# A change to a kernel

A Trainium2 kernel in raw Bass. Each change is traced through the code before it is run; then its result is given, and at the end why.

## The inputs

From the reference program:

~~~python
kernel_name = 'mk_gnn_resnorm_d1_gnn_r32_854637'
_drawn_inputs = setup_inputs
def setup_inputs(seed: int=0):
    np.random.seed(seed)
    _w = jnp.asarray
    def _rec_inputs():
        import jax
        import jax.numpy as jnp
        _gk = jax.random.key(seed)
        x = -0.000202 + 1 * jax.random.normal(jax.random.fold_in(_gk, 1), (50000, 128), jnp.float32)
        src = jax.random.randint(jax.random.fold_in(_gk, 2), (25000,), 0, 50000, jnp.int32)
        dst = jax.random.randint(jax.random.fold_in(_gk, 3), (25000,), 0, 50000, jnp.int32)
        _o = jnp.argsort(dst, stable=True)
        src = src[_o]
        dst = dst[_o]
        edge_attr_128 = -5.16925e-05 + 1.00005 * jax.random.normal(jax.random.fold_in(_gk, 11), (25000, 128), jnp.float32)
        return (x, src, dst, edge_attr_128)
    x, src, dst, edge_attr_128 = _rec_inputs()
    def _L0_gnn_setup():
        import jax, jax.numpy as jnp
        import numpy as np
        N_NODES = 50000
        N_EDGES = 25000
        D = 128
        key = jax.random.key(seed)
        ks = jax.random.split(key, 6)
        node_feat = jax.random.normal(ks[0], (N_NODES, D), dtype=jnp.float32)
        edge_index = jax.random.randint(ks[1], (2, N_EDGES), 0, N_NODES, dtype=jnp.int64)
        edge_attr = jax.random.normal(ks[2], (N_EDGES, D), dtype=jnp.float32)
        W1 = jax.random.normal(ks[3], (D, 2 * D), dtype=jnp.float32) * (1.0 / np.sqrt(D))
        b1 = jnp.zeros((2 * D,), dtype=jnp.float32)
        W2 = jax.random.normal(ks[4], (2 * D, D), dtype=jnp.float32) * (1.0 / np.sqrt(2 * D))
        b2 = jnp.zeros((D,), dtype=jnp.float32)
        return {'node_feat': node_feat, 'edge_index': edge_index, 'edge_attr': edge_attr, 'W1': W1, 'b1': b1, 'W2': W2, 'b2': b2}
    _L0_gnn_all = _L0_gnn_setup()
    _L0_gnn_in = {k: v for k, v in _L0_gnn_all.items() if k in ('W1', 'b1', 'W2', 'b2')}
    del _L0_gnn_all
    return {'x': x, 'src': src, 'dst': dst, 'edge_attr_128': edge_attr_128, 'L0_gnn_W1': _L0_gnn_in['W1'], 'L0_gnn_b1': _L0_gnn_in['b1'], 'L0_gnn_W2': _L0_gnn_in['W2'], 'L0_gnn_b2': _L0_gnn_in['b2']}
def setup_inputs(seed=0):
    import zlib
    import numpy as np
    out = dict(_drawn_inputs(seed))
    spreads = {'L0_gnn_b1': (0.0, 0.1), 'L0_gnn_b2': (0.0, 0.1)}
    factors = {}
    for name, (base, spread) in spreads.items():
        noise = np.random.default_rng([zlib.crc32(name.encode()), seed]).standard_normal(out[name].shape)
        drawn = base * np.exp(spread * noise) if base else spread * noise
        out[name] = jnp.asarray(drawn.astype(out[name].dtype))
    for name, factor in factors.items():
        out[name] = (out[name] * factor).astype(out[name].dtype)
    return out
~~~

## The kernel

This version passes the check below. Parts that the changes do not touch are left out, as marked.

~~~python
import concourse.bass as bass
from concourse import mybir
from contextlib import ExitStack
FP32 = mybir.dt.float32
FP32R = mybir.dt.float32r
INT32 = mybir.dt.int32
ALU = mybir.AluOpType
ACT = mybir.ActivationFunctionType
AX_X = mybir.AxisListType.X
LN_EPS = 1e-5
T = 4
G = 128 * T
P0 = [0, 44, 86, 128]
# ... lines 14 to 22 stand in the diff
    base = c["LAST_BASE"] if g == c["GROUPS"] - 1 else g * G
    return dram[bass.ds(base, G), :].rearrange("(p t) d -> p t d", t=T)
def window_starts(nc, g, c):
    _, starts = nc.values_load_multi_w_load_instructions(
        c["starts_row"][0:1, bass.ds(g, 1), 0:K].rearrange("a g k -> a (g k)"), engines=(mybir.EngineType.SP,),
        min_val=0, max_val=c["LAST_WINDOW"])
    return starts
def start_x(sp, x, g, slot, c):
    sp.dma_start(c["x_sb"][:, slot, :, :], rows(x, g, c)).then_inc(c["x_loaded"][slot], 16)
# ... lines 32 to 37 stand in the diff
    GROUPS, LAST_BASE, LAST_WINDOW, HC = c["GROUPS"], c["LAST_BASE"], c["LAST_WINDOW"], c["HC"]
    assert ROWS * ROW == edges and max(ROWS, GROUPS) <= 128
# ... lines 40 to 57 stand in the diff
    window_start = sb("window_start", [GROUPS, K])
    window_start_i = sb("window_start_i", [GROUPS, K], INT32)
    window = sb("window", [GROUPS, K, EW, 2])
    window_dst = sb("window_dst", [GROUPS, K, EW])
# ... lines 62 to 126 stand in the diff
            def link(ins):
                chain[0] += 1
                ins.then_inc(vec, 1)
# ... lines 130 to 199 stand in the diff
    ident, eps_col, b2_sb, node_in_range = c["ident"], c["eps_col"], c["b2_sb"], c["node_in_range"]
    w1_sb, b1_sb, w2_sb = c["w1_sb"], c["b1_sb"], c["w2_sb"]
# ... lines 202 to 211 stand in the diff
    z = sb("z", [128, ZB, T, D])
    y = sb("y", [128, YB, T, D])
    stats = sb("stats", [128, SB, T, 6])
    mean_var = sb("mean_var", [128, SB, T, 2])
# ... lines 216 to 227 stand in the diff
    h1_ready = sem("h1_ready")
    h2_summed = sem("h2_summed")
    h2_ready = sem("h2_ready")
    z_ready = sem("z_ready")
    stats_ready = sem("stats_ready")
    var_ready = sem("var_ready")
    std_ready = sem("std_ready")
# ... lines 235 to 240 stand in the diff
        @block.sync
        def _(sp):
            def load_x(g):
                if g >= XB:
                    sp.wait_ge(z_ready, g - XB + 1)
                start_x(sp, x, g, g % XB, c)
            def load_ea(g):
                starts = window_starts(nc, g, c)
                if g >= EB:
# ... lines 250 to 259 stand in the diff
                    load_x(g + 2)
            for g in range(GROUPS):
                if inside(g + X_AHEAD):
                    load_x(g + X_AHEAD)
                if inside(g + EA_AHEAD):
# ... lines 265 to 291 stand in the diff
                nc.vector.tensor_tensor(pre_msg[:, g % EB, :, :], pre_msg[:, g % EB, :, :], x_src[:, g % EB, :, :],
                                        ALU.add).then_inc(sum_ready, 1)
            def low_part(g):
                dve.wait_ge(msg_hi_ready, g + 1)
                nc.vector.scalar_tensor_tensor(msg_lo[:, g % EB, :, :], pre_msg[:, g % EB, :, :], 0.0,
                                               msg_hi[:, g % EB, :, :].bitcast(FP32), ALU.max, ALU.subtract).then_inc(msg_lo_ready, 1)
            def add_bias(g):
                dve.wait_ge(h2_summed, g + 1)
                nc.vector.tensor_tensor(h2[:, g % 2, :, :], h2_ps[g % 2][:, :, :], b2_sb[:, :, :].to_broadcast([128, T, D]),
                                        ALU.add).then_inc(h2_ready, 1)
            def add_x(g):
                if g >= ZB:
                    dve.wait_ge(y_ready, g - ZB + 1)
                dve.wait_ge(h2_ready, g + 1)
                nc.vector.scalar_tensor_tensor(z[:, g % ZB, :, :], h2[:, g % 2, :, :], 0.0, x_sb[:, g % XB, :, :],
                                               ALU.max, ALU.add).then_inc(z_ready, 1)
            def statistics(g):
                dve.wait_ge(z_ready, g + 1)
                for t in range(T):
                    last = nc.vector.bn_stats(stats[:, g % SB, t, :], z[:, g % ZB, t, :])
                last.then_inc(stats_ready, 1)
            def aggregate(g):
                dve.wait_ge(stats_ready, g + 1)
                for t in range(T):
                    last = nc.vector.bn_aggr(mean_var[:, g % SB, t, :], stats[:, g % SB, t, :])
                last.then_inc(var_ready, 1)
            def reciprocal(g):
                dve.wait_ge(std_ready, g + 1)
                nc.vector.reciprocal(rstd[:, g % SB, :], std[:, g % SB, :]).then_inc(rstd_ready, 1)
            def shifts(g):
# ... lines 322 to 335 stand in the diff
                add_x(g)
                if inside(g - 2):
                    reciprocal(g - 2)
                statistics(g)
# ... lines 340 to 352 stand in the diff
                act.wait_ge(sum_ready, g + 1)
                nc.scalar.activation(msg_hi[:, g % EB, :, :], pre_msg[:, g % EB, :, :], ACT.Relu).then_inc(msg_hi_ready, 1)
            def copy_hT(g):
                act.wait_ge(hT_summed, g + 1)
                nc.scalar.activation(hT[:, :, :], hT_ps[:, :, :], ACT.Copy).then_inc(hT_copied, 1)
            def hidden(g):
                for h in range(HC):
                    act.wait_ge(h1_summed, g * HC + h + 1)
                    nc.scalar.activation(h1T[:, h, :, :], h1T_ps[h][:, :, :], ACT.Relu, bias=b1_sb[:, h:h + 1]).then_inc(h1_ready, 1)
            def deviation(g):
                act.wait_ge(var_ready, g + 1)
                nc.scalar.activation(std[:, g % SB, :], mean_var[:, g % SB, :, 1], ACT.Sqrt, bias=eps_col[:, :]).then_inc(std_ready, 1)
            def normalize(g, t):
                if t == 0:
                    act.wait_ge(shift_ready, g + 1)
                    if g >= YB:
# ... lines 369 to 378 stand in the diff
                if inside(g + 1):
                    copy_hT(g + 1)
                for t in range(T):
                    if inside(g - 3):
                        last = normalize(g - 3, t)
                    if t == 1 and inside(g + 2):
# ... lines 385 to 396 stand in the diff
                pe.wait_ge(x_loaded[g % XB], (g // XB + 1) * 16)
                for t in range(T):
                    nc.tensor.matmul(hT_ps[:, t, :], x_sb[:, g % XB, t, :], ident[:, :], is_transpose=True,
                                     start=(t == 0), stop=False, skip_group_check=True)
                pe.wait_ge(sel_ready, g + 1)
                pe.wait_ge(msg_lo_ready, g + 1)
                for k in range(K):
                    p0, p1 = P0[k], P0[k + 1]
                    cols = sel[:, g % EB, k, :].rearrange("p (t q) -> p t q", t=T)[:, :, 0:p1 - p0]
                    for part in (msg_hi, msg_lo):
# ... lines 407 to 412 stand in the diff
                for h in range(HC):
                    nc.tensor.matmul(h1T_ps[h][:, :, :], w1_sb[:, h * 128:(h + 1) * 128], hT[:, :, :],
                                     start=True, stop=True).then_inc(h1_summed, 1)
                if inside(g + 1):
# ... lines 417 to 422 stand in the diff
                        last = nc.tensor.matmul(h2_ps[g % 2][:, t, :], h1T[:, h, t, :], w2_sb[:, h, :],
                                                start=(h == 0 and t == 0), stop=(h == HC - 1), skip_group_check=True)
                last.then_inc(h2_summed, 1)
def general_path(nc, x, pairs, edge_attr, out, h_dram, c, sb, sem):
    nodes, D = x.shape
    edges = edge_attr.shape[0]
    HC = c["w2_sb"].shape[1]
    ET = 125
    NT = 125
    EDGE_TILES, NODE_TILES = edges // ET, nodes // NT
    assert EDGE_TILES * ET == edges and NODE_TILES * NT == nodes
    SKIP = float(1 << 20)
    src_dst = sb("g_src_dst", [ET, 2], INT32)
# ... lines 436 to 438 left out
    ea = sb("g_ea", [ET, D])
    xsrc = sb("g_xsrc", [ET, D])
    pre_msg = sb("g_pre_msg", [ET, D])
    msg = sb("g_msg", [ET, D])
    pool_mark = sb("g_pool_mark", [1, 2])
    before = sb("g_before", [ET, ET])
# ... lines 445 to 448 left out
    target = sb("g_target", [ET, 1], INT32)
    h_old = sb("g_h_old", [ET, D])
    h_new = sb("g_h_new", [ET, D])
    x_sb = sb("g_x", [NT, D])
    h_sb = sb("g_h", [NT, D])
    hT = sb("g_hT", [D, NT])
    h1T = sb("g_h1T", [128, HC, NT])
    h2 = sb("g_h2", [NT, D])
    z = sb("g_z", [NT, D])
    stats = sb("g_stats", [NT, 6])
    mean_var = sb("g_mean_var", [NT, 2])
    std = sb("g_std", [NT, 1])
    rstd = sb("g_rstd", [NT, 1])
# ... lines 462 to 466 left out
    xsrc_loaded = sem("g_xsrc_loaded")
    h_old_loaded = sem("g_h_old_loaded")
    dst_f_ready = sem("g_dst_f_ready")
# ... lines 470 to 484 left out
    h1_ready = sem("g_h1_ready")
    h2_summed = sem("g_h2_summed")
    h2_ready = sem("g_h2_ready")
# ... lines 488 to 492 left out
    y_ready = sem("g_y_ready")
    stored = sem("g_stored")
    dst_row_ps, msg_ps = c["prep_ps"]
    hT_ps, (h1_ps, h2_ps) = c["hT_ps"], c["h1T_ps"]
    with nc.Block() as block:
# ... lines 498 to 546 left out
        def _(dve):
# ... lines 548 to 570 left out
            with dve.Fori(0, NODE_TILES) as i:
# ... lines 572 to 574 left out
                nc.vector.tensor_tensor(h2[:, :], h2_ps[0:NT, 0, :], c["b2_sb"][0:NT, 0, :], ALU.add).then_inc(h2_ready, 1)
                dve.wait_ge(h2_ready, n)
                nc.vector.scalar_tensor_tensor(z[:, :], h2[:, :], 0.0, x_sb[:, :], ALU.max, ALU.add).then_inc(z_ready, 1)
                dve.wait_ge(z_ready, n)
                nc.vector.bn_stats(stats[:, :], z[:, :]).then_inc(stats_ready, 1)
                dve.wait_ge(stats_ready, n)
                nc.vector.memset(rstd[:, :], 0.0)
                nc.vector.bn_aggr(mean_var[:, :], stats[:, :]).then_inc(var_ready, 1)
                dve.wait_ge(std_ready, n)
                nc.vector.reciprocal(rstd[:, :], std[:, :]).then_inc(rstd_ready, 1)
                dve.wait_ge(rstd_ready, n)
                nc.vector.tensor_scalar(y[:, :], z[:, :], mean_var[:, 0:1], rstd[:, 0:1], ALU.subtract, ALU.mult).then_inc(y_ready, 1)
        @block.scalar
        def _(act):
            with act.Fori(0, NODE_TILES) as i:
                n = i + 1
                act.wait_ge(hT_ready, n)
                nc.scalar.activation(hT[:, :], hT_ps[:, 0, 0:NT], ACT.Copy).then_inc(hT_copied, 1)
# ... lines 593 to 595 left out
                last.then_inc(h1_ready, 1)
                act.wait_ge(var_ready, n)
                nc.scalar.activation(std[:, :], mean_var[:, 1:2], ACT.Sqrt, bias=c["eps_col"][0:NT, :]).then_inc(std_ready, 1)
        @block.tensor
        def _(pe):
            with pe.Fori(0, EDGE_TILES) as i:
                n = i + 1
                pe.wait_ge(dst_f_ready, n)
                nc.tensor.matmul(dst_row_ps[0:ET, 0:ET], dst_col_f[:, 0:1].to_broadcast([ET, ET]), c["ident"][0:ET, 0:ET],
                                 start=True, stop=True).then_inc(dst_row_ready, 1)
                pe.wait_ge(same_ready, n)
                pe.wait_ge(msg_ready, n)
                nc.tensor.matmul(msg_ps[0:ET, 0:D], same[:, :], msg[:, :], start=True, stop=True).then_inc(msg_summed, 1)
            with pe.Fori(0, NODE_TILES) as i:
                n = i + 1
                pe.wait_ge(tile_loaded, n * 32)
                nc.tensor.transpose(hT_ps[:, 0, 0:NT], h_sb[:, :], c["ident"][0:NT, 0:NT]).then_inc(hT_ready, 1)
                pe.wait_ge(hT_copied, n)
                for k in range(HC):
                    last = nc.tensor.matmul(h1_ps[:, k, 0:NT], c["w1_sb"][:, k * 128:(k + 1) * 128], hT[:, :], start=True, stop=True)
                last.then_inc(h1_summed, 1)
                pe.wait_ge(h1_ready, n)
                for k in range(HC):
                    last = nc.tensor.matmul(h2_ps[0:NT, 0, :], h1T[:, k, :], c["w2_sb"][:, k, :], start=(k == 0), stop=(k == HC - 1))
                last.then_inc(h2_summed, 1)
def gnn_resnorm_kernel(nc, x, dst, pairs, edge_attr, w1, b1, w2, b2, out, h_dram):
    nodes, D = x.shape
    edges = edge_attr.shape[0]
    hidden = w1.shape[1]
    HC = hidden // 128
    GROUPS = -(-nodes // G)
    assert D == 128 and HC * 128 == hidden
    ctx = ExitStack()
    with ctx:
        def sb(name, shape, dt=FP32):
            return ctx.enter_context(nc.sbuf_tensor(name, shape, dt))
        def pb(name, shape, dt=FP32):
            return ctx.enter_context(nc.psum_tensor(name, shape, dt))
        def sem(name):
            return ctx.enter_context(nc.semaphore(name))
        c = dict(
            GROUPS=GROUPS, LAST_BASE=nodes - G, LAST_WINDOW=edges - EW, HC=HC,
            ident=sb("ident", [128, 128]),
            eps_col=sb("eps_col", [128, 1]),
            w1_sb=sb("w1_sb", [128, hidden]),
            b1_sb=sb("b1_sb", [128, HC]),
            w2_sb=sb("w2_sb", [128, HC, D]),
            b2_sb=sb("b2_sb", [128, 1, D]),
            node_in_range=sb("node_in_range", [128, 1, T * WP]),
            src_of=sb("src_of", [128, GROUPS, K], INT32),
            dst_of=sb("dst_of", [128, GROUPS, K]),
# ... lines 647 to 652 stand in the diff
            hT_ps=pb("hT_ps", [128, T, 128]),
            h1T_ps=[pb(f"h1T_ps{h}", [128, T, 128]) for h in range(HC)],
            h2_ps=[pb(f"h2_ps{i}", [128, T, D]) for i in range(2)],
            prep_ps=[pb(f"prep_ps{i}", [128, 512]) for i in range(2)],
        )
        prepare(nc, x, edge_attr, dst, pairs, w1, b1, w2, b2, c, sb, sem)
        windows_fail = nc.values_load(c["general"][0:1, 0:1], min_val=0, max_val=128)
        with nc.If(windows_fail == 0):
            main_path(nc, x, edge_attr, out, c, sb, sem)
        with nc.Else():
            general_path(nc, x, pairs, edge_attr, out, h_dram, c, sb, sem)
def kernel(**inputs):
# ... lines 665 to 669 left out
    laid = {
        "x": inputs["x"],
        "dst": inputs["dst"],
        "pairs": _np.stack([inputs["src"], inputs["dst"]], axis=1),
# ... lines 674 to 690 left out
~~~

## The check

Each version is built for the chip and then run in the instruction-level simulator with its race detector on. The run must end, and the outputs must be finite and agree with the reference within bounds. A version can fail by a data race, a semaphore race, a deadlock, NaN or inf, wrong values, a read of memory that it has not written, or a refusal by the build. The simulator fills memory that was never written with NaN and refuses most reads of bytes that still belong to an earlier tile.

## Change 1, to the kernel above

~~~diff
--- before.py
+++ after.py
@@ -14,9 +14,12 @@
 K = len(P0) - 1
 WP = max(P0[k + 1] - P0[k] for k in range(K))
 EW = 128
-ROWS = 100
+ROWS = 125
+FAR = float(1 << 20)
 EB, XB, ZB, YB, SB = 6, 6, 6, 4, 4
 X_FIRST, X_AHEAD = 3, 5
+SEL_FIRST = 1
+WARM_UP, WARM_UP_MAIN = 3, 2
 GATHER_AHEAD = 3
 EA_FIRST, EA_AHEAD = 1, 5
 def rows(dram, g, c):
@@ -32,6 +35,18 @@
 def start_edge_attr(sp, edge_attr, starts, slot, c):
     for k in range(K):
         sp.dma_start(c["pre_msg"][:, slot, k, :], edge_attr[bass.ds(starts[k], EW), :]).then_inc(c["ea_loaded"][slot], 16)
+def start_gather(nc, x, g, k, c):
+    nc.gpsimd.indirect_dma_start(
+        out=c["x_src"][:, g % EB, k, :], out_offset=None, in_=x,
+        in_offset=bass.IndirectOffsetOnAxis(ap=c["src_of"][:, g, k:k + 1], axis=0)).then_inc(c["xsrc_loaded"][g % EB], 16)
+def select(nc, g, c):
+    nc.vector.tensor_tensor(c["sel"][:, g % EB, :, :], c["node_in_range"][:, :, :].to_broadcast([128, K, T * WP]),
+                            c["dst_of"][:, g:g + 1, :].rearrange("p a k -> p k a").to_broadcast([128, K, T * WP]),
+                            ALU.is_equal).then_inc(c["sel_ready"], 1)
+def keep_warm(nc, times, c):
+    out = c["prep_ps"][0][:, 0:2 * 128]
+    for _ in range(times):
+        nc.tensor.matmul(out, c["w1_sb"][:, 0:128], c["w2_sb"][:, :, :].rearrange("p h n -> p (h n)"), start=True, stop=True)
 def prepare(nc, x, edge_attr, dst, pairs, w1, b1, w2, b2, c, sb, sem):
     edges, = dst.shape
     ROW = edges // ROWS
@@ -40,18 +55,25 @@
     ident, eps_col, b2_sb, node_in_range = c["ident"], c["eps_col"], c["b2_sb"], c["node_in_range"]
     prep_ps = c["prep_ps"]
     window_ps = [c["h2_ps"][0], c["h2_ps"][1], c["h1T_ps"][0]]
+    found_ps = [prep_ps[0][0:GROUPS, 0:ROW + 1], prep_ps[1][0:GROUPS, 0:ROW + 1],
+                prep_ps[0][0:GROUPS, 256:256 + ROW + 1], prep_ps[1][0:GROUPS, 256:256 + ROW + 1]]
+    sums_ps = c["h1T_ps"][1].rearrange("p t n -> p (t n)")[0:1, 0:2]
+    starts_ps = c["h1T_ps"][1].rearrange("p t n -> p (t n)")[0:1, 2:2 + K * GROUPS]
     ones_col = sb("ones_col", [128, 1])
+    last_window = sb("last_window", [GROUPS, 1])
+    row_of = sb("row_of", [ROWS, 1])
+    lowest = sb("lowest", [ROWS, 1])
+    highest = sb("highest", [ROWS, 1])
+    first_of = sb("first_of", [ROWS, 1])
+    next_of = sb("next_of", [ROWS, 1])
     dst_rows = sb("dst_rows", [ROWS, ROW], INT32)
     dst_next = sb("dst_next", [ROWS, 1], INT32)
-    dst_rows_f = sb("dst_rows_f", [ROWS, ROW + 1])
-    last_col = sb("last_col", [ROWS, 1])
+    dst_rows_f = sb("dst_rows_f", [ROWS, ROW + 2])
     unsorted = sb("unsorted", [ROWS, ROW])
+    node_row = sb("node_row", [ROWS, K + 1, GROUPS])
+    row_before = sb("row_before", [ROWS, K + 1, GROUPS])
+    row_holds = sb("row_holds", [ROWS, K + 1, GROUPS])
     range_node = sb("range_node", [GROUPS, K + 1])
-    before = sb("before", [GROUPS, K + 1, ROW])
-    row_count = sb("row_count", [GROUPS, K + 1])
-    row_index = sb("row_index", [GROUPS, K + 1], INT32)
-    row_first = sb("row_first", [GROUPS, K + 1])
-    found_row = sb("found_row", [GROUPS, K + 1, ROW])
     before_in_row = sb("before_in_row", [GROUPS, K + 1, ROW])
     in_row = sb("in_row", [GROUPS, K + 1])
     edge_start = sb("edge_start", [GROUPS, K + 1])
@@ -62,65 +84,66 @@
     too_many = sb("too_many", [GROUPS, K])
     violations = sb("violations", [128, 2])
     general_f = sb("general_f", [1, 1])
+    table_mark = sb("table_mark", [128, 1])
     dst_loaded = sem("dst_loaded")
     next_loaded = sem("next_loaded")
     weights_loaded = sem("weights_loaded")
     pool_consts = sem("pool_consts")
     ident_ready = sem("ident_ready")
     vec = sem("vec")
-    last_col_ready = sem("last_col_ready")
-    last_of_rows = sem("last_of_rows")
     eps_ready = sem("eps_ready")
-    table_mark = sb("table_mark", [128, 1])
-    row_index_ready = sem("row_index_ready")
-    row_found = [sem(f"row_found{k}") for k in range(K + 1)]
+    dst_f_ready = sem("dst_f_ready")
+    row_of_ready = sem("row_of_ready")
+    row_holds_ready = sem("row_holds_ready")
+    row_found = sem("row_found")
+    start_ready = sem("start_ready")
     starts_ready = sem("starts_ready")
+    starts_summed = sem("starts_summed")
+    starts_row_ready = sem("starts_row_ready")
     window_loaded = [sem(f"window_loaded{k}") for k in range(K)]
     window_dst_ready = sem("window_dst_ready")
-    window_T_ready = sem("window_T_ready")
+    src_T_ready = sem("src_T_ready")
+    dst_T_ready = sem("dst_T_ready")
+    src_of_ready = sem("src_of_ready")
     flags_ready = sem("flags_ready")
     flags_summed = sem("flags_summed")
-    starts_row_ready = sem("starts_row_ready")
     with nc.Block() as block:
         @block.sync
         def _(sp):
             sp.dma_start(dst_rows[:, :], dst.rearrange("(r e) -> r e", e=ROW)).then_inc(dst_loaded, 16)
-            sp.dma_start(dst_next[0:ROWS - 1, :], bass.AP(dst.tensor, ROW, [[ROW, ROWS - 1], [1, 1]]),
-                         allow_slow_non_contiguous=True).then_inc(next_loaded, 16)
-            sp.dma_start(dst_next[ROWS - 1:ROWS, :], dst[edges - 1:edges].rearrange("(a e) -> a e", a=1)).then_inc(next_loaded, 16)
             sp.dma_start(c["w1_sb"][:, :], w1).then_inc(weights_loaded, 16)
             sp.dma_start(c["w2_sb"][:, :, :], w2.rearrange("(c p) n -> p c n", p=128)).then_inc(weights_loaded, 16)
             for h in range(HC):
                 sp.dma_start(c["b1_sb"][:, h:h + 1], b1[h * 128:(h + 1) * 128].rearrange("(p a) -> p a", a=1)).then_inc(weights_loaded, 16)
             sp.dma_start(b2_sb[:, 0, :], b2.rearrange("(a n) -> a n", a=1).to_broadcast([128, b2.shape[0]])).then_inc(weights_loaded, 16)
-            sp.wait_ge(weights_loaded, 16 * (3 + HC))
-            sp.wait_ge(next_loaded, 32)
             for g in range(X_FIRST):
                 start_x(sp, x, g, g, c)
             sp.wait_ge(starts_row_ready, 1)
             for g in range(EA_FIRST):
                 start_edge_attr(sp, edge_attr, window_starts(nc, g, c), g, c)
+            sp.wait_ge(weights_loaded, 16 * (3 + HC))
         @block.gpsimd
         def _(pool):
-            for k in range(K + 1):
-                nc.gpsimd.iota(range_node[:, k:k + 1], pattern=[[0, 1]], base=0, channel_multiplier=G,
-                               allow_small_or_imprecise_dtypes=True).then_inc(pool_consts, 1)
+            nc.gpsimd.iota(row_of[:, :], pattern=[[0, 1]], base=0, channel_multiplier=1,
+                           allow_small_or_imprecise_dtypes=True).then_inc(pool_consts, 1)
+            nc.gpsimd.iota(node_row[:, :, :], pattern=[[0, K + 1], [G, GROUPS]], base=0, channel_multiplier=0,
+                           allow_small_or_imprecise_dtypes=True).then_inc(pool_consts, 1)
+            nc.gpsimd.iota(range_node[:, :], pattern=[[0, K + 1]], base=0, channel_multiplier=G,
+                           allow_small_or_imprecise_dtypes=True).then_inc(pool_consts, 1)
             nc.gpsimd.memset(ident[:, :], 0.0).then_inc(pool_consts, 1)
-            pool.wait_ge(pool_consts, K + 2)
+            pool.wait_ge(pool_consts, 4)
             nc.gpsimd.affine_select(out=ident[:, :], in_=ident[:, :], compare_op=ALU.not_equal, fill=1.0,
                                     base=0, pattern=[[-1, 128]], channel_multiplier=1).then_inc(ident_ready, 1)
             nc.gpsimd.iota(node_in_range[:, 0, :].rearrange("p (t q) -> p t q", t=T), pattern=[[1, T], [T, WP]], base=0,
                            channel_multiplier=0, allow_small_or_imprecise_dtypes=True).then_inc(pool_consts, 1)
-            pool.wait_ge(row_index_ready, 1)
-            for k in range(K + 1):
-                nc.gpsimd.indirect_dma_start(
-                    out=found_row[:, k, :], out_offset=None, in_=dst.rearrange("(r e) -> r e", e=ROW),
-                    in_offset=bass.IndirectOffsetOnAxis(ap=row_index[:, k:k + 1], axis=0)).then_inc(row_found[k], 16)
-            pool.wait_ge(starts_ready, 1)
             for k in range(K):
+                pool.wait_ge(start_ready, k + 1)
                 nc.gpsimd.indirect_dma_start(
                     out=window[:, k, :, :].rearrange("g e a -> g (e a)"), out_offset=None, in_=pairs,
                     in_offset=bass.IndirectOffsetOnAxis(ap=window_start_i[:, k:k + 1], axis=0)).then_inc(window_loaded[k], 16)
+            for k in range(K):
+                pool.wait_ge(src_of_ready, k + 1)
+                start_gather(nc, x, 0, k, c)
         @block.vector
         def _(dve):
             chain = [0]
@@ -130,70 +153,108 @@
                 dve.wait_ge(vec, chain[0])
             nc.vector.memset(eps_col[:, :], LN_EPS).then_inc(eps_ready, 1)
             nc.vector.memset(ones_col[:, :], 1.0)
-            dve.wait_ge(pool_consts, K + 1)
+            nc.vector.memset(violations[:, :], 0.0)
+            nc.vector.memset(last_window[:, :], float(LAST_WINDOW))
+            dve.wait_ge(pool_consts, 1)
+            nc.vector.tensor_scalar(lowest[:, :], row_of[:, :], FAR, -1.0, ALU.mult, ALU.add)
+            nc.vector.tensor_scalar(highest[:, :], row_of[:, :], -(ROWS - 1.5), FAR, ALU.add, ALU.mult)
+            nc.vector.tensor_scalar(dst_rows_f[:, 0:1], row_of[:, :], float(ROW), None, ALU.mult).then_inc(row_of_ready, 1)
+            dve.wait_ge(pool_consts, 2)
+            for k in range(K + 1):
+                nc.vector.tensor_scalar(node_row[:, k, :], node_row[:, k, :], float(LAST_BASE), float(T * P0[k]), ALU.min, ALU.add)
+            dve.wait_ge(pool_consts, 3)
             for k in range(K + 1):
                 last = nc.vector.tensor_scalar(range_node[:, k:k + 1], range_node[:, k:k + 1], float(LAST_BASE), float(T * P0[k]),
                                                ALU.min, ALU.add)
             link(last)
             dve.wait_ge(dst_loaded, 16)
-            nc.vector.tensor_copy(last_col[:, :], dst_rows[:, ROW - 1:ROW]).then_inc(last_col_ready, 1)
-            dve.wait_ge(last_of_rows, 1)
+            nc.vector.tensor_tensor(first_of[:, :], dst_rows[:, 0:1], lowest[:, :], ALU.min)
+            dve.wait_ge(next_loaded, 32)
+            link(nc.vector.tensor_tensor(next_of[:, :], dst_next[:, :], highest[:, :], ALU.max))
+            for ks in (slice(0, 1), slice(1, K + 1)):
+                link(nc.vector.tensor_scalar(row_before[:, ks, :], node_row[:, ks, :], first_of[:, 0:1], None, ALU.is_gt))
+                for k in range(K + 1)[ks]:
+                    nc.vector.scalar_tensor_tensor(row_holds[:, k, :], node_row[:, k, :], next_of[:, 0:1], row_before[:, k, :],
+                                                   ALU.is_le, ALU.mult).then_inc(row_holds_ready, 1)
             for k in range(K + 1):
-                last = nc.vector.tensor_scalar(before[:, k, 0:ROWS], prep_ps[0][0:GROUPS, 0:ROWS], range_node[:, k:k + 1], None,
-                                               ALU.is_lt, ALU.add, accum_out=row_count[:, k:k + 1])
+                dve.wait_ge(row_found, k + 1)
+                link(nc.vector.tensor_scalar(before_in_row[:, k, :], found_ps[k][:, 1:ROW + 1], range_node[:, k:k + 1], None,
+                                             ALU.is_lt, ALU.add, accum_out=in_row[:, k:k + 1]))
+                if k < K:
+                    nc.vector.scalar_tensor_tensor(window_start_i[:, k:k + 1], found_ps[k][:, 0:1], in_row[:, k:k + 1],
+                                                   last_window[:, :], ALU.add, ALU.min).then_inc(start_ready, 1)
+                last = nc.vector.tensor_tensor(edge_start[:, k:k + 1], found_ps[k][:, 0:1], in_row[:, k:k + 1], ALU.add)
+                if k == K - 1:
+                    link(last)
+                    nc.vector.tensor_scalar(window_start[:, :], edge_start[:, 0:K], float(LAST_WINDOW), None,
+                                            ALU.min).then_inc(starts_ready, 1)
             link(last)
-            nc.vector.tensor_scalar(row_index[:, :], row_count[:, :], float(ROWS - 1), None, ALU.min).then_inc(row_index_ready, 1)
-            link(nc.vector.tensor_scalar(row_first[:, :], row_count[:, :], float(ROWS - 1), float(ROW), ALU.min, ALU.mult))
-            nc.vector.memset(violations[:, :], 0.0)
-            nc.vector.tensor_copy(dst_rows_f[:, 0:ROW], dst_rows[:, :])
-            dve.wait_ge(next_loaded, 32)
-            link(nc.vector.tensor_copy(dst_rows_f[:, ROW:ROW + 1], dst_next[:, :]))
-            link(nc.vector.tensor_tensor(unsorted[:, :], dst_rows_f[:, 0:ROW], dst_rows_f[:, 1:ROW + 1], ALU.is_gt))
-            link(nc.vector.reduce_max(violations[0:ROWS, 0:1], unsorted[:, :], AX_X))
-            for k in range(K + 1):
-                dve.wait_ge(row_found[k], 16)
-                last = nc.vector.tensor_scalar(before_in_row[:, k, :], found_row[:, k, :], range_node[:, k:k + 1], None,
-                                               ALU.is_lt, ALU.add, accum_out=in_row[:, k:k + 1])
-            link(last)
-            link(nc.vector.tensor_tensor(edge_start[:, :], row_first[:, :], in_row[:, :], ALU.add))
-            nc.vector.tensor_scalar(window_start_i[:, :], edge_start[:, 0:K], float(LAST_WINDOW), None, ALU.min).then_inc(starts_ready, 1)
-            link(nc.vector.tensor_scalar(window_start[:, :], edge_start[:, 0:K], float(LAST_WINDOW), None, ALU.min))
             link(nc.vector.tensor_tensor(too_many[:, :], edge_start[:, 1:K + 1], window_start[:, :], ALU.subtract))
             link(nc.vector.tensor_scalar(too_many[:, :], too_many[:, :], float(EW), None, ALU.is_gt))
-            nc.vector.reduce_max(violations[0:GROUPS, 1:2], too_many[:, :], AX_X).then_inc(flags_ready, 1)
-            dve.wait_ge(flags_summed, 1)
+            nc.vector.reduce_max(violations[0:GROUPS, 1:2], too_many[:, :], AX_X)
+            dve.wait_ge(starts_summed, 1)
             nc.vector.tensor_copy(c["starts_row"][:, :, 0:K].rearrange("a g k -> a k g"),
-                                  prep_ps[1][0:1, 2:2 + K * GROUPS].rearrange("a (k g) -> a k g", k=K)).then_inc(starts_row_ready, 1)
-            link(nc.vector.reduce_max(general_f[:, :], prep_ps[1][0:1, 0:2], AX_X))
-            nc.vector.tensor_copy(c["general"][:, :], general_f[:, :])
-            for k in range(K):
+                                  starts_ps.rearrange("a (k g) -> a k g", k=K)).then_inc(starts_row_ready, 1)
+            def window_nodes(k):
                 dve.wait_ge(window_loaded[k], 16)
                 nc.vector.tensor_scalar(window_dst[:, k, :], window[:, k, :, 1], range_node[:, k:k + 1], None,
                                         ALU.subtract).then_inc(window_dst_ready, 1)
-            for k in range(K):
-                dve.wait_ge(window_T_ready, k + 1)
-                nc.vector.tensor_copy(c["src_of"][:, :, k], window_ps[k][:, 0, 0:GROUPS])
-                nc.vector.tensor_copy(c["dst_of"][:, :, k], window_ps[k][:, 1, 0:GROUPS])
+            def source_nodes(k):
+                dve.wait_ge(src_T_ready, k + 1)
+                nc.vector.tensor_copy(c["src_of"][:, :, k], window_ps[k][:, 0, 0:GROUPS]).then_inc(src_of_ready, 1)
+            def target_nodes(k):
+                dve.wait_ge(dst_T_ready, k + 1)
+                return nc.vector.tensor_copy(c["dst_of"][:, :, k], window_ps[k][:, 1, 0:GROUPS])
+            window_nodes(0)
+            source_nodes(0)
+            dve.wait_ge(dst_f_ready, 1)
+            link(nc.vector.tensor_copy(dst_rows_f[:, ROW + 1:ROW + 2], dst_next[:, :]))
+            link(nc.vector.tensor_tensor(unsorted[:, :], dst_rows_f[:, 1:ROW + 1], dst_rows_f[:, 2:ROW + 2], ALU.is_gt))
+            window_nodes(1)
+            source_nodes(1)
+            nc.vector.reduce_max(violations[0:ROWS, 0:1], unsorted[:, :], AX_X).then_inc(flags_ready, 1)
+            target_nodes(0)
+            window_nodes(2)
+            source_nodes(2)
+            target_nodes(1)
+            link(target_nodes(2))
+            dve.wait_ge(flags_summed, 1)
+            link(nc.vector.reduce_max(general_f[:, :], sums_ps, AX_X))
+            nc.vector.tensor_copy(c["general"][:, :], general_f[:, :])
+            dve.wait_ge(pool_consts, 5)
+            for g in range(SEL_FIRST):
+                select(nc, g, c)
         @block.scalar
         def _(act):
+            act.dma_start(dst_next[0:ROWS - 1, :], bass.AP(dst.tensor, ROW, [[ROW, ROWS - 1], [1, 1]]),
+                          allow_slow_non_contiguous=True).then_inc(next_loaded, 16)
+            act.dma_start(dst_next[ROWS - 1:ROWS, :], dst[edges - 1:edges].rearrange("(a e) -> a e", a=1)).then_inc(next_loaded, 16)
             act.wait_ge(eps_ready, 1)
             nc.scalar.activation(table_mark[:, :], eps_col[:, :], ACT.Sqrt)
+            act.wait_ge(dst_loaded, 16)
+            nc.scalar.activation(dst_rows_f[:, 1:ROW + 1], dst_rows[:, :], ACT.Copy).then_inc(dst_f_ready, 1)
         @block.tensor
         def _(pe):
+            pe.wait_ge(dst_f_ready, 1)
+            pe.wait_ge(row_of_ready, 1)
+            for k in range(K + 1):
+                pe.wait_ge(row_holds_ready, k + 1)
+                nc.tensor.matmul(found_ps[k], row_holds[:, k, :], dst_rows_f[:, 0:ROW + 1], start=True, stop=True).then_inc(row_found, 1)
             pe.wait_ge(ident_ready, 1)
-            pe.wait_ge(last_col_ready, 1)
-            nc.tensor.matmul(prep_ps[0][0:GROUPS, 0:ROWS], last_col[:, :].to_broadcast([ROWS, GROUPS]),
-                             ident[0:ROWS, 0:ROWS], start=True, stop=True).then_inc(last_of_rows, 1)
+            pe.wait_ge(starts_ready, 1)
+            for k in range(K):
+                last = nc.tensor.matmul(starts_ps[:, k * GROUPS:(k + 1) * GROUPS], window_start[:, k:k + 1],
+                                        ident[0:GROUPS, 0:GROUPS], start=True, stop=True)
+            last.then_inc(starts_summed, 1)
+            for k in range(K):
+                pe.wait_ge(window_loaded[k], 16)
+                nc.tensor.transpose(window_ps[k][:, 0, 0:GROUPS], window[:, k, :, 0], ident[0:GROUPS, 0:GROUPS]).then_inc(src_T_ready, 1)
+                pe.wait_ge(window_dst_ready, k + 1)
+                nc.tensor.transpose(window_ps[k][:, 1, 0:GROUPS], window_dst[:, k, :], ident[0:GROUPS, 0:GROUPS]).then_inc(dst_T_ready, 1)
             pe.wait_ge(flags_ready, 1)
-            nc.tensor.matmul(prep_ps[1][0:1, 0:2], ones_col[:, :], violations[:, :], start=True, stop=True)
-            for k in range(K):
-                last = nc.tensor.matmul(prep_ps[1][0:1, 2 + k * GROUPS:2 + (k + 1) * GROUPS], window_start[:, k:k + 1],
-                                        ident[0:GROUPS, 0:GROUPS], start=True, stop=True)
-            last.then_inc(flags_summed, 1)
-            for k in range(K):
-                pe.wait_ge(window_dst_ready, k + 1)
-                nc.tensor.transpose(window_ps[k][:, 0, 0:GROUPS], window[:, k, :, 0], ident[0:GROUPS, 0:GROUPS])
-                nc.tensor.transpose(window_ps[k][:, 1, 0:GROUPS], window_dst[:, k, :], ident[0:GROUPS, 0:GROUPS]).then_inc(window_T_ready, 1)
+            nc.tensor.matmul(sums_ps, ones_col[:, :], violations[:, :], start=True, stop=True).then_inc(flags_summed, 1)
+            pe.wait_ge(weights_loaded, 16 * (3 + HC))
+            keep_warm(nc, WARM_UP, c)
 def main_path(nc, x, edge_attr, out, c, sb, sem):
     D = x.shape[1]
     GROUPS, LAST_BASE, LAST_WINDOW, HC = c["GROUPS"], c["LAST_BASE"], c["LAST_WINDOW"], c["HC"]
@@ -202,10 +263,9 @@
     src_of, dst_of = c["src_of"], c["dst_of"]
     hT_ps, h1T_ps, h2_ps = c["hT_ps"], c["h1T_ps"], c["h2_ps"]
     x_sb, pre_msg, x_loaded, ea_loaded = c["x_sb"], c["pre_msg"], c["x_loaded"], c["ea_loaded"]
-    x_src = sb("x_src", [128, EB, K, D])
+    x_src, sel = c["x_src"], c["sel"]
     msg_hi = sb("msg_hi", [128, EB, K, D], FP32R)
     msg_lo = sb("msg_lo", [128, EB, K, D], FP32R)
-    sel = sb("sel", [128, EB, K, T * WP], FP32R)
     hT = sb("hT", [128, T, 128])
     h1T = sb("h1T", [128, HC, T, 128])
     h2 = sb("h2", [128, 2, T, D])
@@ -216,12 +276,11 @@
     std = sb("std", [128, SB, T])
     rstd = sb("rstd", [128, SB, T])
     shift = sb("shift", [128, SB, T])
-    xsrc_loaded = [sem(f"xsrc_loaded{u}") for u in range(EB)]
+    xsrc_loaded, sel_ready = c["xsrc_loaded"], c["sel_ready"]
     out_stored = [sem(f"out_stored{u}") for u in range(YB)]
     sum_ready = sem("sum_ready")
     msg_hi_ready = sem("msg_hi_ready")
     msg_lo_ready = sem("msg_lo_ready")
-    sel_ready = sem("sel_ready")
     hT_summed = sem("hT_summed")
     hT_copied = sem("hT_copied")
     h1_summed = sem("h1_summed")
@@ -235,6 +294,21 @@
     rstd_ready = sem("rstd_ready")
     shift_ready = sem("shift_ready")
     y_ready = sem("y_ready")
+    y_pool_ready = sem("y_pool_ready")
+    last_h2_summed = sem("last_h2_summed")
+    last_h2_ready = sem("last_h2_ready")
+    last_z_ready = sem("last_z_ready")
+    last_stats_ready = sem("last_stats_ready")
+    last_var_ready = sem("last_var_ready")
+    last_std_ready = sem("last_std_ready")
+    last_rstd_ready = sem("last_rstd_ready")
+    last_shift_ready = sem("last_shift_ready")
+    last_y_ready = sem("last_y_ready")
+    last_y_dve_ready = sem("last_y_dve_ready")
+    last_stored = sem("last_stored")
+    LAST = GROUPS - 1
+    HALVES = [(0, 1), (2, 3)]
+    DONE = LAST * G - LAST_BASE
     def inside(g):
         return 0 <= g < GROUPS
     with nc.Block() as block:
@@ -250,10 +324,15 @@
                     sp.wait_ge(msg_lo_ready, g - EB + 1)
                 start_edge_attr(sp, edge_attr, starts, g % EB, c)
             def store(g):
-                sp.wait_ge(y_ready, g + 1)
-                if g == GROUPS - 1:
-                    sp.wait_ge(out_stored[(g - 1) % YB], 16 * ((g - 1) // YB + 1))
+                if g < LAST - 2:
+                    sp.wait_ge(y_ready, g + 1)
+                else:
+                    sp.wait_ge(y_pool_ready, g - (LAST - 2) + 1)
                 sp.dma_start(rows(out, g, c), y[:, g % YB, :, :]).then_inc(out_stored[g % YB], 16)
+            def store_last(a):
+                t0, t1 = HALVES[a][0], HALVES[a][1] + 1
+                sp.dma_start(out[LAST_BASE + DONE:LAST_BASE + G, :].rearrange("(p t) d -> p t d", t=T)[:, t0:t1, :],
+                             y[DONE // T:128, LAST % YB, t0:t1, :]).then_inc(last_stored, 16)
             for g in range(EA_FIRST, EA_AHEAD):
                 load_ea(g)
                 if X_FIRST <= g + 2 < X_AHEAD:
@@ -265,27 +344,34 @@
                     load_ea(g + EA_AHEAD)
                 if inside(g - 4):
                     store(g - 4)
-            for g in range(GROUPS - 4, GROUPS):
+            for g in range(GROUPS - 4, LAST):
                 store(g)
+            sp.wait_ge(last_y_ready, 2)
+            store_last(0)
+            sp.wait_ge(last_y_ready, 3)
+            sp.wait_ge(last_y_dve_ready, 1)
+            store_last(1)
             for slot in range(YB):
-                sp.wait_ge(out_stored[slot], 16 * len(range(slot, GROUPS, YB)))
+                sp.wait_ge(out_stored[slot], 16 * len(range(slot, LAST, YB)))
+            sp.wait_ge(last_stored, 16 * len(HALVES))
         @block.gpsimd
         def _(pool):
-            for g in range(GROUPS):
+            for g in range(1, GROUPS):
                 if g == GATHER_AHEAD - 1:
                     pool.wait_ge(sum_ready, 1)
                 if g >= GATHER_AHEAD:
                     pool.wait_ge(hT_copied, g - GATHER_AHEAD + 1)
                 for k in range(K):
-                    nc.gpsimd.indirect_dma_start(
-                        out=x_src[:, g % EB, k, :], out_offset=None, in_=x,
-                        in_offset=bass.IndirectOffsetOnAxis(ap=src_of[:, g, k:k + 1], axis=0)).then_inc(xsrc_loaded[g % EB], 16)
+                    start_gather(nc, x, g, k, c)
+            for g in (LAST - 2, LAST - 1):
+                pool.wait_ge(shift_ready, g + 1)
+                pool.wait_ge(out_stored[g % YB], (g // YB) * 16)
+                for t in range(T):
+                    last = nc.gpsimd.tensor_scalar(y[:, g % YB, t, :], z[:, g % ZB, t, :], rstd[:, g % SB, t:t + 1],
+                                                   shift[:, g % SB, t:t + 1], ALU.mult, ALU.add)
+                last.then_inc(y_pool_ready, 1)
         @block.vector
         def _(dve):
-            def select(g):
-                nc.vector.tensor_tensor(sel[:, g % EB, :, :], node_in_range[:, :, :].to_broadcast([128, K, T * WP]),
-                                        dst_of[:, g:g + 1, :].rearrange("p a k -> p k a").to_broadcast([128, K, T * WP]),
-                                        ALU.is_equal).then_inc(sel_ready, 1)
             def add_edge_attr(g):
                 dve.wait_ge(ea_loaded[g % EB], (g // EB + 1) * (16 * K))
                 dve.wait_ge(xsrc_loaded[g % EB], (g // EB + 1) * (16 * K))
@@ -322,14 +408,38 @@
                 dve.wait_ge(rstd_ready, g + 1)
                 nc.vector.scalar_tensor_tensor(shift[:, g % SB, :], mean_var[:, g % SB, :, 0], -1.0, rstd[:, g % SB, :],
                                                ALU.mult, ALU.mult).then_inc(shift_ready, 1)
-            for g in range(3):
-                select(g)
+            def last_half(a):
+                t0, t1 = HALVES[a][0], HALVES[a][1] + 1
+                dve.wait_ge(last_h2_summed, t1)
+                nc.vector.tensor_tensor(h2[:, LAST % 2, t0:t1, :], h2_ps[LAST % 2][:, t0:t1, :],
+                                        b2_sb[:, :, :].to_broadcast([128, t1 - t0, D]), ALU.add).then_inc(last_h2_ready, 1)
+                dve.wait_ge(last_h2_ready, a + 1)
+                nc.vector.scalar_tensor_tensor(z[:, LAST % ZB, t0:t1, :], h2[:, LAST % 2, t0:t1, :], 0.0,
+                                               x_sb[:, LAST % XB, t0:t1, :], ALU.max, ALU.add).then_inc(last_z_ready, 1)
+            def last_variance(a):
+                dve.wait_ge(last_z_ready, a + 1)
+                for t in HALVES[a]:
+                    last = nc.vector.bn_stats(stats[:, LAST % SB, t, :], z[:, LAST % ZB, t, :])
+                last.then_inc(last_stats_ready, 1)
+                dve.wait_ge(last_stats_ready, a + 1)
+                for t in HALVES[a]:
+                    last = nc.vector.bn_aggr(mean_var[:, LAST % SB, t, :], stats[:, LAST % SB, t, :])
+                last.then_inc(last_var_ready, 1)
+            def last_shift(a):
+                t0, t1 = HALVES[a][0], HALVES[a][1] + 1
+                dve.wait_ge(last_std_ready, a + 1)
+                nc.vector.reciprocal(rstd[:, LAST % SB, t0:t1], std[:, LAST % SB, t0:t1]).then_inc(last_rstd_ready, 1)
+                dve.wait_ge(last_rstd_ready, a + 1)
+                nc.vector.scalar_tensor_tensor(shift[:, LAST % SB, t0:t1], mean_var[:, LAST % SB, t0:t1, 0], -1.0,
+                                               rstd[:, LAST % SB, t0:t1], ALU.mult, ALU.mult).then_inc(last_shift_ready, 1)
+            for g in range(SEL_FIRST, 3):
+                select(nc, g, c)
             add_edge_attr(0)
+            low_part(0)
             add_edge_attr(1)
-            low_part(0)
+            low_part(1)
             add_edge_attr(2)
-            low_part(1)
-            for g in range(GROUPS):
+            for g in range(LAST):
                 add_bias(g)
                 if inside(g + 2):
                     low_part(g + 2)
@@ -340,13 +450,25 @@
                 if inside(g - 2):
                     shifts(g - 2)
                 if inside(g + 3):
-                    select(g + 3)
+                    select(nc, g + 3, c)
                 aggregate(g)
                 if inside(g + 3):
                     add_edge_attr(g + 3)
-            for g in (GROUPS - 2, GROUPS - 1):
-                reciprocal(g)
-                shifts(g)
+            reciprocal(LAST - 2)
+            shifts(LAST - 2)
+            dve.wait_ge(y_ready, LAST - ZB + 1)
+            last_half(0)
+            reciprocal(LAST - 1)
+            shifts(LAST - 1)
+            last_variance(0)
+            last_half(1)
+            last_shift(0)
+            last_variance(1)
+            last_shift(1)
+            dve.wait_ge(last_shift_ready, 2)
+            dve.wait_ge(out_stored[LAST % YB], (LAST // YB) * 16)
+            nc.vector.tensor_scalar(y[:, LAST % YB, T - 1, :], z[:, LAST % ZB, T - 1, :], rstd[:, LAST % SB, T - 1:T],
+                                    shift[:, LAST % SB, T - 1:T], ALU.mult, ALU.add).then_inc(last_y_dve_ready, 1)
         @block.scalar
         def _(act):
             def high_part(g):
@@ -369,10 +491,18 @@
                         act.wait_ge(out_stored[g % YB], (g // YB) * 16)
                 return nc.scalar.activation(y[:, g % YB, t, :], z[:, g % ZB, t, :], ACT.Identity,
                                             bias=shift[:, g % SB, t:t + 1], scale=rstd[:, g % SB, t:t + 1])
+            def last_deviation(a):
+                t0, t1 = HALVES[a][0], HALVES[a][1] + 1
+                act.wait_ge(last_var_ready, a + 1)
+                nc.scalar.activation(std[:, LAST % SB, t0:t1], mean_var[:, LAST % SB, t0:t1, 1], ACT.Sqrt,
+                                     bias=eps_col[:, :]).then_inc(last_std_ready, 1)
+            def last_normalize(t):
+                nc.scalar.activation(y[:, LAST % YB, t, :], z[:, LAST % ZB, t, :], ACT.Identity,
+                                     bias=shift[:, LAST % SB, t:t + 1], scale=rstd[:, LAST % SB, t:t + 1]).then_inc(last_y_ready, 1)
             high_part(0)
+            copy_hT(0)
             high_part(1)
-            copy_hT(0)
-            for g in range(GROUPS):
+            for g in range(LAST):
                 hidden(g)
                 if inside(g - 2):
                     deviation(g - 2)
@@ -385,12 +515,21 @@
                         high_part(g + 2)
                 if inside(g - 3):
                     last.then_inc(y_ready, 1)
-            deviation(GROUPS - 2)
-            deviation(GROUPS - 1)
-            for g in range(GROUPS - 3, GROUPS):
-                for t in range(T):
-                    last = normalize(g, t)
-                last.then_inc(y_ready, 1)
+            deviation(LAST - 2)
+            hidden(LAST)
+            for t in range(T):
+                if t == 2:
+                    deviation(LAST - 1)
+                last = normalize(LAST - 3, t)
+            last.then_inc(y_ready, 1)
+            last_deviation(0)
+            act.wait_ge(last_shift_ready, 1)
+            act.wait_ge(out_stored[LAST % YB], (LAST // YB) * 16)
+            last_normalize(0)
+            last_normalize(1)
+            last_deviation(1)
+            act.wait_ge(last_shift_ready, 2)
+            last_normalize(2)
         @block.tensor
         def _(pe):
             def sum_hT(g):
@@ -407,6 +546,7 @@
                         last = nc.tensor.matmul(hT_ps[:, :, p0:p1], part[:, g % EB, k, :], cols,
                                                 start=False, stop=(k == K - 1), skip_group_check=True)
                 last.then_inc(hT_summed, 1)
+            keep_warm(nc, WARM_UP_MAIN, c)
             sum_hT(0)
             for g in range(GROUPS):
                 pe.wait_ge(hT_copied, g + 1)
@@ -417,6 +557,14 @@
                     sum_hT(g + 1)
                 if inside(g - 2):
                     pe.wait_ge(h2_ready, g - 1)
+                if g == LAST:
+                    pe.wait_ge(h1_ready, GROUPS * HC)
+                    for t in range(T):
+                        for h in range(HC):
+                            last = nc.tensor.matmul(h2_ps[g % 2][:, t, :], h1T[:, h, t, :], w2_sb[:, h, :],
+                                                    start=(h == 0 and t == 0), stop=(h == HC - 1), skip_group_check=True)
+                        last.then_inc(last_h2_summed, 1)
+                    break
                 for h in range(HC):
                     pe.wait_ge(h1_ready, g * HC + h + 1)
                     for t in range(T):
@@ -647,6 +795,10 @@
             starts_row=sb("starts_row", [1, GROUPS, 4], INT32),
             general=sb("general", [1, 1], INT32),
             pre_msg=sb("pre_msg", [128, EB, K, D]),
+            x_src=sb("x_src", [128, EB, K, D]),
+            sel=sb("sel", [128, EB, K, T * WP], FP32R),
+            sel_ready=sem("sel_ready"),
+            xsrc_loaded=[sem(f"xsrc_loaded{u}") for u in range(EB)],
             x_sb=sb("x_sb", [128, XB, T, D]),
             ea_loaded=[sem(f"ea_loaded{u}") for u in range(EB)],
             x_loaded=[sem(f"x_loaded{u}") for u in range(XB)],
~~~

### Trace

1. Hunks in order.
- Constants: `ROWS` 100 to 125, so `ROW` = 25000/125 = 200; new `FAR`, `SEL_FIRST`, warm-up counts.
- Helpers `start_gather`, `select`, `keep_warm` (matmul into `prep_ps[0][:, 0:256]`).
- `prepare` buffers: `found_ps[0..3]` in the two `prep_ps` banks, `sums_ps` and `starts_ps` in `h1T_ps[1]`, `dst_rows_f` [125, 202], `node_row`, `row_before`, `row_holds` [125, 4, 98].
- `prepare` streams: the row search moves from a gather to PE matmuls; the `dst_next` DMAs move to ACT; `window_T_ready` splits into `src_T_ready` and `dst_T_ready`; group 0's gathers and select move here.
- `main_path`: `x_src`, `sel`, `xsrc_loaded`, `sel_ready` come from `c`; Pool normalizes groups LAST-2 and LAST-1; group LAST runs in halves under `last_*` semaphores.
- Kernel body: allocates the four moved objects.

2. Constants. K = 3, WP = 44, GROUPS = 98, LAST = 97, LAST_BASE = 49488, DONE = 49664 - 49488 = 176, DONE // T = 44. `found_ps[0]`, `[1]` cover columns 0:201 and `[2]`, `[3]` columns 256:457, all under 512. `starts_ps` covers 2:296. Every region fits its 2 KiB bank.

3. Pool constants. Increments: `row_of` 1, `node_row` 2, `range_node` 3, `ident` memset 4, `node_in_range` 5. DVE waits for 1, 2, 3 and 5 before the matching reads; Pool waits for 4 before `affine_select`. The counts match.

4. DVE head. `lowest`, `highest` and the in-place `node_row` updates precede `link(last)` on `range_node`; `first_of` precedes `link` on `next_of`; `row_before` is linked before `row_holds` reads it. `dst_rows_f[:, 0:1]` is covered by `row_of_ready`, columns 1:201 by `dst_f_ready`; PE waits on both. `row_holds` is first < node <= next, with row 0's first forced to -1 and row 124's next forced to 524288, so sorted `dst` selects exactly one row. Values stay below 2^24 except `lowest`, which only enters a min.

5. `found_ps` banks. `found_ps[0]` and `found_ps[2]` share the bank of `prep_ps[0]`, both on partitions 0:98. PE loop:
`pe.wait_ge(row_holds_ready, k + 1)`, then `matmul(found_ps[k], ...).then_inc(row_found, 1)`.
DVE issues all four `row_holds` writes, then loops `dve.wait_ge(row_found, k + 1)` and reads `found_ps[k]` three times.
- k = 0: DVE waits `row_found >= 1`, then reads `prep_ps[0]` columns 0:201.
- PE's k = 2 matmul writes `prep_ps[0]` columns 256:457 and waits only on `row_holds_ready >= 3`.
Is that write ordered against DVE's k = 0 reads? `row_holds_ready` is raised before those reads, so PE is not behind them. `row_found >= 1` names matmul 0 only, so DVE is not behind matmul 2. No line orders the pair. The Trainium skill, page "PSUM — Partial Sum Buffer", states that two engines on one bank and quadrant collide even at disjoint columns, and that guards go by bank, not address. The same holds for DVE's k = 1 reads of `prep_ps[1]` (`row_found >= 2`) against matmul 3. The bytes are disjoint, and `start=True` clears bits, not data, so values survive without an overlap in time. An unordered same-bank pair stands.

6. `h1T_ps[1]`. PE writes `starts_ps`, DVE copies after `starts_summed`. PE's later `sums_ps` matmul waits on `flags_ready`, which DVE raises after that copy in its own queue. DVE's read of `sums_ps` waits on `flags_summed`. Both directions close. `too_many`'s `reduce_max` into `violations[:, 1:2]` also precedes `flags_ready`.

7. `window_ps` banks. Each is one [128, 4, 128] fp32 bank. PE per k: `wait window_loaded[k]`, source transpose into `[:, 0, 0:98]` raising `src_T_ready`, `wait window_dst_ready >= k + 1`, target transpose into `[:, 1, 0:98]` raising `dst_T_ready`.
DVE: `window_nodes(0)` raises `window_dst_ready` to 1, then `source_nodes(0)` waits `src_T_ready >= 1` and copies `window_ps[0][:, 0, 0:98]`.
Does the copy come before or after the target transpose? The transpose needs the source transpose issued and `window_dst_ready >= 1`; the copy needs the source transpose done and follows the same `window_nodes(0)`. Both are released by the same two events and neither waits on the other. The removed code read both halves only after `window_T_ready`, attached to the second transpose. PE write and DVE read now meet in one bank on all four quadrants, for k = 0, 1 and 2 alike. A second unordered same-bank pair, with overlap in time likely.

8. `keep_warm` in `prepare`. It writes `prep_ps[0][:, 0:256]` after `flags_ready`, behind every DVE read of `found_ps`, and after `weights_loaded >= 80`. The moving operand is [128, 256]. That closes. SP's wait on `weights_loaded` moved to the end of its stream and still precedes the block's end.

9. Group 0 gathers. Pool waits `src_of_ready >= k + 1` before `start_gather(nc, x, 0, k, c)`; three DMAs give `xsrc_loaded[0]` = 48, which `add_edge_attr(0)` awaits. `sel_ready` is 1 after `prepare`, then 2 and 3, matching `sel_ready >= g + 1`. `select` follows `link(target_nodes(2))`.

10. Last group on PSUM. `h2_ps[97 % 2]` = `h2_ps[1]`, one bank. PE raises `last_h2_summed` after each t = 0..3 with no wait between. `last_half(0)` waits `last_h2_summed >= 2` and reads `[:, 0:2, :]`, while the matmuls for t = 2, 3 write `[:, 2:4, :]` of the same bank. No line holds either side back; `reciprocal(95)` and `shifts(95)` ahead of it only delay DVE. A third unordered same-bank pair.

11. Tail counts. ACT raises `y_ready` for groups 0..93 in the loop (g = 3..96) and for 94 after it: 95 in all. `store(g)` for g < 95 waits at most 95. `add_x(96)` waits 91; the tail waits `LAST - ZB + 1` = 92. `shift_ready` reaches 95 in the loop, 96 and 97 in the tail; Pool waits 96 and 97. `out_stored[3]` wait for g = 95 is 23 × 16, met by groups 3..91; g = 96 on slot 0 needs 24 × 16, groups 0..92. Slot 1 for group 97 needs 24 × 16, groups 1..93. Final waits count `range(slot, 97, 4)`. `last_y_ready` reaches 3, `last_stored` 32. ACT's `deviation(95)` precedes DVE's `reciprocal(95)` with `var_ready` already 97; no cycle appears.

12. Last store. `store_last` writes rows 49664:50000 = 336 rows = 84 partitions × 4, from `y[44:128]`. Group 96 ends at row 49664, so the removed `out_stored` wait guarded an overlap that no longer exists. Pool's operands `y`, `z`, `rstd`, `shift` are all SBUF.

13. Weighing. Counts, ranges and values hold, and no deadlock was found. Three PE-write against DVE-read pairs share a bank with nothing ordering them. First met is matmul 2 into `prep_ps[0]` against the read of `found_ps[0]` (step 5); next the target transpose against `source_nodes(k)` (step 7), the tightest in time; last the halves of `h2_ps[1]` (step 10). All are unordered on every schedule. The bytes are disjoint, so a detector that went by bytes alone would let the run pass; the check counts bank conflicts as races. The forecast is a PSUM bank conflict in `prepare`.

Verdict before the run: it fails with a data race (chance of passing: 14 in 100).

### Result

The version failed with a data race.

~~~text
PsumBankConflict: PSUM bank conflict (core 0): DVE READ(prep_ps0) and the earlier PE WRITE(prep_ps0) both use PSUM bank 5, partitions 0-31, and nothing orders them: the earlier instruction is PE instruction #3 and engine DVE is only synchronized with PE instructions through #1.
Prior Instruction I-252 :  PE Matmult wait:S[row_holds_ready]>=3 out=[dt.float32@prep_ps0_set+256:[[512, 98], [1, 201]]] in=[dt.float32@dst_rows_f_set:[[202, 125], [1, 201]], dt.float32@row_holds_set+196:[[392, 125], [1, 98]]] start_tensor_calc=True stop_tensor_calc=True tile_size=(128, 128) tile_position=(0, 0)  update:S[row_found]++1
Current Instruction I-176 : DVE TensorScalarPtr wait:S[row_found]>=1 out=[dt.float32@before_in_row_set:[[800, 98], [1, 200]], dt.float32@in_row_set:[[4, 98], [1, 1]]] in=[dt.float32@prep_ps0_set+1:[[512, 98], [1, 200]], dt.float32@range_node_set:[[4, 98], [1, 1]]] op0=AluOpType.is_lt reverse0=False op1=AluOpType.add reverse1=False apply_transpose=False is_tensor_scalar_addr=False is_scalar_tensor_tensor=False is_tensor_tensor_scan=False negate_second_output=False  update:S[vec]++1
~~~

## Trying a fix

Step 5 found it: PE #3 (I-252) writes `found_ps[2]` in `prep_ps0`, bank 5; DVE's I-176 read of `found_ps[0]` knows PE only through #1. A repair needs four banks here; the patch also adds one wait for each pair of steps 7 and 10.

~~~diff
--- before.py
+++ after.py
@@ -57,5 +57,6 @@
     window_ps = [c["h2_ps"][0], c["h2_ps"][1], c["h1T_ps"][0]]
     found_ps = [prep_ps[0][0:GROUPS, 0:ROW + 1], prep_ps[1][0:GROUPS, 0:ROW + 1],
-                prep_ps[0][0:GROUPS, 256:256 + ROW + 1], prep_ps[1][0:GROUPS, 256:256 + ROW + 1]]
+                c["hT_ps"].rearrange("p t n -> p (t n)")[0:GROUPS, 0:ROW + 1],
+                c["h1T_ps"][0].rearrange("p t n -> p (t n)")[0:GROUPS, 0:ROW + 1]]
     sums_ps = c["h1T_ps"][1].rearrange("p t n -> p (t n)")[0:1, 0:2]
     starts_ps = c["h1T_ps"][1].rearrange("p t n -> p (t n)")[0:1, 2:2 + K * GROUPS]
@@ -251,4 +252,5 @@
                 nc.tensor.transpose(window_ps[k][:, 0, 0:GROUPS], window[:, k, :, 0], ident[0:GROUPS, 0:GROUPS]).then_inc(src_T_ready, 1)
                 pe.wait_ge(window_dst_ready, k + 1)
+                pe.wait_ge(src_of_ready, k + 1)
                 nc.tensor.transpose(window_ps[k][:, 1, 0:GROUPS], window_dst[:, k, :], ident[0:GROUPS, 0:GROUPS]).then_inc(dst_T_ready, 1)
             pe.wait_ge(flags_ready, 1)
@@ -561,4 +563,6 @@
                     pe.wait_ge(h1_ready, GROUPS * HC)
                     for t in range(T):
+                        if t == HALVES[1][0]:
+                            pe.wait_ge(last_h2_ready, 1)
                         for h in range(HC):
                             last = nc.tensor.matmul(h2_ps[g % 2][:, t, :], h1T[:, h, t, :], w2_sb[:, h, :],
~~~

`hT_ps` is idle in `prepare`, and `h1T_ps[0]` is rewritten only after `window_dst_ready >= 2`, behind every search read. The target transpose now follows the source copy, and `last_half(0)` reads before the matmuls of t = 2. Neither new wait needs anything that PE issues later, so no cycle forms. The remaining risk is a second fault in the long tail or in the first group's gathers, which the early stop hid. Chance of passing: 81 in 100.

The patched version passed the check.

The pass confirms that the patched version orders every bank access that the detector watched in that run; it was not run on a chip. The patch cures the fault, but "A repair needs four banks here" is false: PE waits behind DVE's reads would also order the pair. Given up are the source copy's overlap with the target transpose, and the t = 2, 3 matmuls' with `last_half(0)`'s bias add. `prep_ps[1]`, idle in `main_path`, could hold the second half. No run tested either wait alone.

## Why change 1 failed

The rule comes from the Trainium skill, page "PSUM — Partial Sum Buffer": two engines on one bank and 32-partition quadrant collide even at disjoint columns, so guards go by bank. Before the change, one matmul served the row search and DVE waited for it; both window transposes preceded the reads. By that page a run on the chip would be harmed whenever the two overlap in time: status 1004 and mostly wrong reads (not run on a chip).

The trace in hindsight. Step 5 decided it, and the result settles the doubt of step 13: for two engines in PSUM, as here, the detector goes by bank and quadrant, not by bytes alone. Two slips do not bear on the verdict. Step 5's three reads of `found_ps[k]` hold for k < K only; at k = 3 there are two. Step 4's exception to the 2^24 limit leaves out `highest`, whose magnitude reaches 123.5 × 2^20, though it only enters a max. The failing run stopped before the pairs of steps 7 and 10, and the patched version orders both, so no run shows either one failing. Step 8's "precedes the block's end" leans on a block end that orders the engines, which no printed line states; PE also waits for `weights_loaded` itself.

To carry over. When a change packs several matmul outputs into one PSUM bank at different columns and reads each after its own count, check whether the wait before each read also covers every other matmul into that bank and quadrant, or whether a wait holds that matmul back until the read is done.
